# A change to a kernel

A Trainium2 kernel in Tile for eight cores. Each change is traced through the code before it is run; then its result is given, and at the end why.

## The inputs

From the reference program:

~~~python
kernel_name = 'mk_seq_preln_d1_jaxref_r4_0e1c33'
~~~

The reference program's inputs, by name, type and shape, before any split over the cores:

~~~text
L0_attn_x: bfloat16 [4, 2048, 256]
L0_attn_Wq: bfloat16 [256, 256]
L0_attn_Wm: bfloat16 [256, 256]
L0_attn_W1: bfloat16 [256, 512]
L0_attn_W2: bfloat16 [512, 256]
L0_attn_g1: bfloat16 [256]
L0_attn_b1: bfloat16 [256]
L0_attn_g2: bfloat16 [256]
L0_attn_b2: bfloat16 [256]
L0_ffn_sim_matrix: bfloat16 [256, 8]
L0_ffn_gates: bfloat16 [8]
L0_ffn_q_proj: bfloat16 [8, 256, 128]
L0_ffn_k_proj: bfloat16 [8, 256, 128]
L0_ffn_v_proj: bfloat16 [8, 256, 128]
L0_ffn_o_proj: bfloat16 [8, 128, 256]
~~~

## The kernel

This version passes the check below.

~~~python
import numpy as np
import ml_dtypes
import concourse.bass as bass
from concourse import library_config, mybir
from concourse.libnrt import PhysicalAddress, get_dma_mask_from_physical, logical_to_physical_core_id
BF = mybir.dt.bfloat16
F32 = mybir.dt.float32
U32 = mybir.dt.uint32
ET = mybir.EngineType
AF = mybir.ActivationFunctionType
OP = mybir.AluOpType
AX = mybir.AxisListType
LN_EPS = 1e-5
ATTN_EPS = 1e-6
NORM_EPS = 1e-12
def input_shard_spec():
    return {"L0_attn_x": (("core_a", "core_b"), None, None)}
def _phys(node, lg):
    return logical_to_physical_core_id(lg % 128, node, trn_type="TRN2")
def _route(arm, rank):
    node = arm.node_id_4 & 1
    src = _phys(node, arm.logical)
    dst = _phys(node, arm.logical - arm.logical % 8 + rank)
    pa = PhysicalAddress.from_phys(dst)
    return dict(pid=pa.pnc, routing_id=arm.pa.rid, dma_engine_mask=get_dma_mask_from_physical(src, dst))
def _incs_at_zero(arm):
    node = arm.node_id_4 & 1
    base = arm.logical
    return sum(
        bin(get_dma_mask_from_physical(_phys(node, base + q), _phys(node, base))).count("1")
        for q in range(1, 8)
    )
def kernel(tc, ins, outs):
    nc = tc.nc
    out = outs[0]
    V, A, T, G, S = nc.vector, nc.scalar, nc.tensor, nc.gpsimd, nc.sync
    eye = np.eye(128, dtype=np.float32)
    jm = np.full((128, 128), 1.0 / 256, np.float32)
    blk = np.kron(np.eye(4, dtype=np.float32), np.ones((32, 32), np.float32))
    cst_np = np.concatenate([eye, eye - jm, -jm, blk, np.ones((128, 2), np.float32)], 1)
    cst_d = nc.inline_tensor(cst_np.astype(ml_dtypes.bfloat16), name="cst_tab")
    low = np.where(np.tril(np.ones((128, 128))) > 0, 0.0, -1e30)
    dm_np = np.stack([np.concatenate([low, np.full((128, 128), -1e30 if hh == 0 else 0.0)], 1) for hh in range(2)])
    dm_d = nc.inline_tensor(dm_np.astype(ml_dtypes.bfloat16), name="dm_tab")
    NC_ = cst_np.shape[1]
    with (
        tc.sbuf_pool(name="w", bufs=1) as wp,
        tc.sbuf_pool(name="tmp", bufs=2) as tp,
        tc.psum_pool(name="ps", bufs=2) as pp,
    ):
        def psA(dt=F32, shape=(128, 1024)):
            return pp.tile(list(shape), dt, tag="A", bufs=2, name="psA")
        def psB(dt=F32, shape=(128, 512)):
            return pp.tile(list(shape), dt, tag="B", bufs=3, name="psB")
        def psL(dt=F32, shape=(128, 512)):
            return pp.tile(list(shape), dt, tag="L", bufs=1, name="psL")
        xin = ins["L0_attn_x"]
        x = wp.tile([128, 8, 256], BF, name="x", tag="s3")
        hs = S.partition_id() % 2
        xv = xin[0].rearrange("(i h p) c -> p h i c", h=2, p=128)
        for ch in range(2):
            S.dma_start(
                out=x[:, ch * 4:ch * 4 + 4],
                in_=xv[:, bass.ds(hs, 1), ch * 4:ch * 4 + 4].rearrange("p h i c -> p (h i) c"),
            )
        cst = wp.tile([128, NC_], BF, name="cst")
        A.dma_start(out=cst[:], in_=cst_d[:, :])
        wq = wp.tile([128, 2, 256], BF, name="wq")
        A.dma_start(out=wq[:], in_=ins["L0_attn_Wq"].rearrange("(k p) n -> p k n", p=128))
        wm = wp.tile([128, 2, 256], BF, name="wm")
        S.dma_start(out=wm[:], in_=ins["L0_attn_Wm"].rearrange("(k p) n -> p k n", p=128))
        w2 = wp.tile([128, 4, 256], BF, name="w2")
        S.dma_start(out=w2[:], in_=ins["L0_attn_W2"].rearrange("(k p) n -> p k n", p=128))
        rows = wp.tile([128, 4, 256], BF, name="rows")
        for n, nm in enumerate(["g1", "g2", "b1", "b2"]):
            S.dma_start(out=rows[:, n], in_=ins["L0_attn_" + nm][:].partition_broadcast(128))
        w1 = wp.tile([128, 2, 512], BF, name="w1")
        S.dma_start(out=w1[:], in_=ins["L0_attn_W1"].rearrange("(k p) n -> p k n", p=128))
        sim = wp.tile([128, 2, 8], BF, name="sim")
        S.dma_start(out=sim[:], in_=ins["L0_ffn_sim_matrix"].rearrange("(p k) e -> p k e", k=2))
        gts = wp.tile([128, 8], BF, name="gts")
        S.dma_start(out=gts[:], in_=ins["L0_ffn_gates"][:].partition_broadcast(128))
        pw = []
        for nm in ["k_proj", "v_proj", "q_proj"]:
            w = wp.tile([128, 8, 2, 128], BF, name="w" + nm)
            S.dma_start(out=w[:], in_=ins["L0_ffn_" + nm].rearrange("e (p k) d -> p e k d", k=2))
            pw.append(w)
        wk, wv, wqp = pw
        wo = wp.tile([128, 8, 256], BF, name="wo")
        S.dma_start(out=wo[:], in_=ins["L0_ffn_o_proj"].rearrange("e d c -> d e c"))
        dmb = wp.tile([128, 2, 128], BF, name="dmb")
        S.dma_start(out=dmb[:].rearrange("p s c -> p (s c)"), in_=dm_d[bass.ds(hs, 1)].rearrange("h p c -> p (h c)"))
        G.load_library(library_config.all_libraries[10])
        A.preload_act_table_set("natural_log_exp_and_others")
        ident = cst[:, 0:128]
        cdiag = cst[:, 128:256]
        coff = cst[:, 256:384]
        bmask = cst[:, 384:512]
        bmask1 = cst[:, 384:513]
        VO = 512
        CW = 512 + 512
        kvs_r = wp.tile([128, 2, 129], F32, name="kvs_r")
        kvb = wp.tile([128, 2, CW], BF, name="kvb")
        kvr = wp.tile([128, 2, CW], BF, name="kvr")
        recv = wp.tile([128, 8, 8, 256], BF, name="recv")
        eps = wp.tile([128, 2], F32, name="eps")
        V.memset(eps[:, 0:1], LN_EPS)
        V.memset(eps[:, 1:2], ATTN_EPS)
        wdr = [tc.dram_tile([32, 128], BF, name=f"wdr{ch}") for ch in range(2)]
        def rsqrt(o, i, bias=None):
            if bias is None:
                A.activation(out=o, in_=i, func=AF.Ln)
            else:
                A.activation(out=o, in_=i, func=AF.Ln, bias=bias)
            r = A.activation(out=o, in_=o, func=AF.Exp, scale=-0.5)
            return getattr(r, "ins", r)
        with (
            tc.collective(replica_groups=[list(range(8))], shared_outs=[kvs_r[:], kvr[:], recv[:]], sems=11) as cc,
        ):
            wu = wp.tile([128, 512], BF, name="wu")
            V.memset(wu[:], 1.0)
            def warm(o, n):
                for _ in range(n):
                    T.matmul(o, lhsT=wu[:, 0:128], rhs=wu[:, 0:o.shape[-1]], start=True, stop=True, skip_group_check=True)
            mq = psL(F32, (128, 2, 256))
            warm(mq[:].rearrange("p m n -> p (m n)"), 8)
            for m in range(2):
                for k in range(2):
                    T.matmul(mq[:, m], lhsT=cdiag if k == m else coff, rhs=wq[:, k], start=(k == 0), stop=(k == 1))
            wqc = wp.tile([128, 2, 256], BF, name="wqc")
            A.copy(out=wqc[:], in_=mq[:])
            mv0 = wp.tile([128, 8, 2], F32, name="mv0")
            rs0 = wp.tile([128, 8], F32, name="rs0")
            xT = wp.tile([128, 2, 1024], BF, name="xT", tag="s1")
            vq = wp.tile([128, 8, 2, 130], BF, name="vq", tag="s4")
            V.memset(vq[:, :, :, 128:130], 1.0)
            feat = wp.tile([128, 8, 256], BF, name="feat", tag="s2")
            fT = wp.tile([128, 2, 1024], BF, name="fT")
            y = wp.tile([128, 8, 256], F32, name="y")
            ones = wp.tile([128, 128], BF, name="ones")
            G.memset(ones[:], 1.0)
            iot = wp.tile([128, 4, 8], U32, name="iot")
            for e in range(8):
                G.memset(iot[:, :, e], e)
            bsum = wp.tile([128, 256], F32, name="bsum")
            def stats0(ch):
                for it in range(ch * 4, ch * 4 + 4):
                    st = tp.tile([128, 6], F32, name="st", bufs=4)
                    V.bn_stats(out=st[:], in_=x[:, it])
                    V.bn_aggr(out=mv0[:, it], in_=st[:])
            def rstd0(ch):
                cs = slice(ch * 4, ch * 4 + 4)
                rsqrt(rs0[:, cs], mv0[:, cs, 1], eps[:, 0:1])
            def xtr(ch):
                xtp = psB(BF, (128, 2, 512))
                for j in range(4):
                    for k in range(2):
                        T.transpose(xtp[:, k, j * 128:(j + 1) * 128], x[:, ch * 4 + j, k * 128:(k + 1) * 128], ident)
                (A.copy if ch == 0 else V.tensor_copy)(out=xT[:, :, ch * 512:(ch + 1) * 512], in_=xtp[:])
            def qmm(ch):
                qs = []
                for j2 in range(2):
                    qp = psA(F32, (128, 4, 256)) if ch == 1 else (psB if j2 == 0 else psL)(F32, (128, 2, 256))
                    for j in range(2):
                        it = ch * 4 + j2 * 2 + j
                        for k in range(2):
                            T.matmul(qp[:, j], lhsT=xT[:, k, it * 128:(it + 1) * 128], rhs=wqc[:, k], start=(k == 0), stop=(k == 1))
                    qs.append(qp)
                return qs
            exs = [tp.tile([128, 4, 256], BF, name="ex") for _ in range(2)]
            def qexp(ch, qs):
                for j in range(4):
                    A.activation(out=exs[ch][:, j], in_=qs[j // 2][:, j % 2], func=AF.Exp, scale=rs0[:, ch * 4 + j:ch * 4 + j + 1])
            def qval(ch, qs, j, on_act):
                it = ch * 4 + j
                o = vq[:, it, :, 0:128]
                i_ = qs[j // 2][:, j % 2].rearrange("p (g d) -> p g d", g=2)
                if on_act:
                    A.activation(out=o, in_=i_, func=AF.Copy, scale=rs0[:, it:it + 1])
                else:
                    V.tensor_scalar(out=o, in0=i_, scalar1=rs0[:, it:it + 1], scalar2=None, op0=OP.mult)
            def qfeat(ch):
                cs = slice(ch * 4, ch * 4 + 4)
                ex = exs[ch]
                V.tensor_scalar(out=ex[:], in0=ex[:], scalar1=1.0, scalar2=None, op0=OP.min)
                V.scalar_tensor_tensor(
                    out=feat[:, cs].rearrange("p t (g d) -> p t g d", g=2), in0=vq[:, cs, :, 0:128], scalar=1.0,
                    in1=ex[:].rearrange("p t (g d) -> p t g d", g=2), op0=OP.add, op1=OP.max)
            def kvacc(ch):
                for it in range(ch * 4, ch * 4 + 4):
                    for g in range(2):
                        T.matmul(kvp[:, g * 129:(g + 1) * 129], lhsT=feat[:, it, g * 128:(g + 1) * 128], rhs=vq[:, it, g, 0:129],
                                 start=(it == 0 and g == 0), stop=(it == 7), skip_group_check=True)
            def ftr(ch):
                ftp = psB(BF, (128, 2, 512))
                for j in range(4):
                    for g in range(2):
                        T.transpose(ftp[:, g, j * 128:(j + 1) * 128], feat[:, ch * 4 + j, g * 128:(g + 1) * 128], ident)
                return ftp
            def xplus(it):
                G.tensor_tensor(out=y[:, it], in0=x[:, it], in1=bsum[:], op=OP.add)
            def mkbase(it):
                xn = tp.tile([128, 256], F32, name="xn")
                V.tensor_scalar(out=xn[:], in0=x[:, it], scalar1=mv0[:, it, 0:1], scalar2=rs0[:, it:it + 1], op0=OP.subtract, op1=OP.mult)
                G.tensor_tensor(out=y[:, it], in0=xn[:], in1=y[:, it], op=OP.add)
            G.tensor_tensor(out=bsum[:], in0=rows[:, 2], in1=rows[:, 3], op=OP.add)
            for it in range(8):
                xplus(it)
            xtr(0)
            stats0(0)
            xtr(1)
            rstd0(0)
            q0 = qmm(0)
            stats0(1)
            qexp(0, q0)
            rstd0(1)
            q1 = qmm(1)
            for j in range(4):
                qval(0, q0, j, False)
            qexp(1, q1)
            qval(1, q1, 0, False)
            qval(1, q1, 1, False)
            qval(1, q1, 2, True)
            qval(1, q1, 3, True)
            qfeat(0)
            wmT = wp.tile([128, 2, 256], BF, name="wmT")
            wtp = psB(BF, (128, 2, 256))
            for m in range(2):
                for k in range(2):
                    T.transpose(wtp[:, m, k * 128:(k + 1) * 128], wm[:, k, m * 128:(m + 1) * 128], ident)
            A.copy(out=wmT[:], in_=wtp[:])
            kvp = psB()
            warm(kvp[:], 8)
            kvacc(0)
            ftp0 = ftr(0)
            junk = wp.tile([128, 256], BF, name="junk")
            rsum = wp.tile([128, 6], F32, name="rsum")
            wmcg = wp.tile([128, 2, 256], BF, name="wmcg")
            w2cg = wp.tile([128, 4, 256], BF, name="w2cg")
            wsrc = [(wm[:, n], wmcg[:, n]) for n in range(2)] + [(w2[:, n], w2cg[:, n]) for n in range(4)]
            for n in range(1):
                A.activation(out=junk[:], in_=wsrc[n][0], func=AF.Copy, scale=-1.0 / 256, accum_out=rsum[:, n:n + 1])
            A.copy(out=fT[:, :, 0:512], in_=ftp0[:])
            wf = wp.tile([128, 2, 512], BF, name="wf", tag="s5")
            qfeat(1)
            kvacc(1)
            kvs = wp.tile([128, 2, 129], F32, name="kvs")
            V.tensor_tensor(out=kvs[:], in0=kvp[:, 0:258].rearrange("p (g d) -> p g d", g=2), in1=bmask1.unsqueeze(1).to_broadcast([128, 2, 129]), op=OP.mult)
            for arm in tc.SwitchCoreId([ET.Pool], n=256):
                cc.remote_dma(kvs_r[:], kvs[:], remote_sem=cc.sems[0], **_route(arm, (arm.logical % 8) ^ 1))
            ftp1 = ftr(1)
            A.copy(out=fT[:, :, 512:1024], in_=ftp1[:])
            for k in range(2):
                wfp = psB()
                for m in range(2):
                    T.matmul(wfp[:], lhsT=wmT[:, m, k * 128:(k + 1) * 128], rhs=w1[:, m], start=(m == 0), stop=(m == 1))
                A.copy(out=wf[:, k], in_=wfp[:])
            for n in range(1, 6):
                A.activation(out=junk[:], in_=wsrc[n][0], func=AF.Copy, scale=-1.0 / 256, accum_out=rsum[:, n:n + 1])
            sq = wp.tile([128, 2, 8], BF, name="sq")
            V.tensor_tensor(out=sq[:], in0=sim[:], in1=sim[:], op=OP.mult)
            snp = psL()
            for k in range(2):
                T.matmul(snp[:, 0:8], lhsT=ones[:], rhs=sq[:, k], start=(k == 0), stop=(k == 1))
            sg = wp.tile([128, 8], F32, name="sg")
            V.tensor_scalar(out=sg[:], in0=gts[:], scalar1=-80.0, scalar2=None, op0=OP.max)
            for n in range(3):
                V.tensor_scalar(out=wsrc[n][1], in0=wsrc[n][0], scalar1=rsum[:, n:n + 1], scalar2=None, op0=OP.add)
            cc.wait_inc(cc.sems[0], 16, acquire=[kvs_r[:]])
            kvbd = wp.tile([128, 2, 128], BF, name="kvbd")
            ksum = wp.tile([128, 2], F32, name="ksum")
            ksbd = wp.tile([128, 2, 128], BF, name="ksbd")
            V.tensor_tensor(out=ksum[:], in0=kvs[:, :, 128], in1=kvs_r[:, :, 128], op=OP.add)
            for g in range(2):
                V.tensor_scalar(out=ksbd[:, g], in0=bmask, scalar1=ksum[:, g:g + 1], scalar2=None, op0=OP.mult)
            V.tensor_tensor(out=kvbd[:], in0=kvs[:, :, 0:128], in1=kvs_r[:, :, 0:128], op=OP.add)
            for n in range(3, 6):
                V.tensor_scalar(out=wsrc[n][1], in0=wsrc[n][0], scalar1=rsum[:, n:n + 1], scalar2=None, op0=OP.add)
            for it in range(8):
                mkbase(it)
            msgT = [wp.tile([128, 2, 512], BF, name=f"msgT{ch}") for ch in range(2)]
            hT = [wp.tile([128, 4, 512], BF, name=f"hT{ch}", tag=f"s{ch + 1}") for ch in range(2)]
            def linden(ch):
                tk = slice(ch * 512, ch * 512 + 512)
                if ch == 0:
                    dps = [psB()[:] for _ in range(2)]
                else:
                    d2 = psA(F32, (128, 2, 512))
                    dps = [d2[:, g] for g in range(2)]
                for g in range(2):
                    T.matmul(dps[g], lhsT=ksbd[:, g], rhs=fT[:, g, tk], start=True, stop=True)
                dens = []
                for g in range(2):
                    den = tp.tile([128, 512], F32, name="den")
                    A.activation(out=den[:], in_=dps[g], func=AF.Ln, bias=eps[:, 1:2])
                    A.activation(out=den[:], in_=den[:], func=AF.Exp, scale=-1.0)
                    dens.append(den)
                return dens
            def linnum(ch, dens):
                tk = slice(ch * 512, ch * 512 + 512)
                nps = psA(F32, (128, 2, 512))
                if ch == 0:
                    warm(nps[:, 0], 8)
                for g in range(2):
                    T.matmul(nps[:, g], lhsT=kvbd[:, g], rhs=fT[:, g, tk], start=True, stop=True)
                for g in range(2):
                    V.tensor_tensor(out=msgT[ch][:, g], in0=nps[:, g], in1=dens[g][:], op=OP.mult)
            def mlp1(ch, jj):
                hp = psA(F32, (128, 2, 512))
                for j2 in range(2):
                    j4 = jj * 2 + j2
                    for k in range(2):
                        T.matmul(hp[:, j2], lhsT=wf[:, k, j4 * 128:(j4 + 1) * 128], rhs=msgT[ch][:, k], start=(k == 0), stop=(k == 1))
                if jj == 0 or ch == 1:
                    A.activation(out=hT[ch][:, jj * 2:jj * 2 + 2], in_=hp[:], func=AF.Relu)
                else:
                    V.tensor_scalar(out=hT[ch][:, jj * 2:jj * 2 + 2], in0=hp[:], scalar1=0.0, scalar2=None, op0=OP.max)
            ss = wp.tile([128, 2, 8], F32, name="ss")
            rr = wp.tile([128, 2, 8], F32, name="rr")
            mv2 = wp.tile([128, 8, 2], F32, name="mv2")
            rs2 = wp.tile([128, 8], F32, name="rs2")
            def half(i0, n, q, ps, on_act):
                ch = i0 // 4
                pc = ps(F32, (128, n, 256))
                if ch == 0:
                    warm(pc[:].rearrange("p u c -> p (u c)"), 1)
                src, wt, nk = (msgT[ch], wmcg, 2) if q == 0 else (hT[ch], w2cg, 4)
                for u in range(n):
                    j = i0 % 4 + u
                    for k in range(nk):
                        T.matmul(pc[:, u], lhsT=src[:, k, j * 128:(j + 1) * 128], rhs=wt[:, k], start=(k == 0), stop=(k == nk - 1))
                for p in range(0, n, 2):
                    for u in range(p, p + 2):
                        A.activation(out=junk[:], in_=pc[:, u], func=AF.Square, scale=1.0 / 16, accum_out=ss[:, q, i0 + u:i0 + u + 1])
                    last = rsqrt(rr[:, q, i0 + p:i0 + p + 2], ss[:, q, i0 + p:i0 + p + 2], eps[:, 0:1])
                    for u in range(p, p + 2):
                        it = i0 + u
                        tt = tp.tile([128, 256], F32, name="tt", bufs=4)
                        if on_act:
                            A.activation(out=tt[:], in_=pc[:, u], func=AF.Copy, scale=rr[:, q, it:it + 1])
                            G.tensor_tensor(out=tt[:], in0=tt[:], in1=rows[:, q], op=OP.mult)
                        else:
                            V.scalar_tensor_tensor(out=tt[:], in0=pc[:, u], scalar=rr[:, q, it:it + 1], in1=rows[:, q], op0=OP.mult, op1=OP.mult)
                        (G if q == 0 else V).tensor_tensor(out=y[:, it], in0=tt[:], in1=y[:, it], op=OP.add)
                    if q == 1:
                        for u in range(p, p + 2):
                            st = tp.tile([128, 6], F32, name="st", bufs=4)
                            V.bn_stats(out=st[:], in_=y[:, i0 + u])
                            V.bn_aggr(out=mv2[:, i0 + u], in_=st[:])
                return last
            wrt = wp.tile([128, 8, 8], BF, name="wrt")
            qT = wp.tile([128, 1024], BF, name="qT", tag="s5")
            wb = wp.tile([128, 2, 32, 128], BF, name="wb")
            bc = [128, 4, 8]
            zs = [wp.tile([128, 4, 256], BF, name=f"z{ch}") for ch in range(2)]
            zns = [wp.tile([128, 4], F32, name=f"zn{ch}") for ch in range(2)]
            rzs = [wp.tile([128, 4, 8], F32, name=f"rz{ch}") for ch in range(2)]
            zTs = [wp.tile([128, 2, 512], BF, name=f"zT{ch}") for ch in range(2)]
            Ls = [wp.tile([128, 4, 8], F32, name=f"L{ch}") for ch in range(2)]
            m8s = [wp.tile([128, 4, 8], F32, name=f"m8{ch}") for ch in range(2)]
            mfx = wp.tile([128, 2, 4, 8, 32], BF, name="mfx", tag="s3")
            G.memset(mfx[:], 0.0)
            mfs = [mfx[:, ch, :, :, 0] for ch in range(2)]
            def rstd2(i0, n):
                rsqrt(rs2[:, i0:i0 + n], mv2[:, i0:i0 + n, 1], eps[:, 0:1])
            nm2 = wp.tile([128, 8], F32, name="nm2")
            def zmk(it):
                if it < 4:
                    V.tensor_scalar(out=zs[it // 4][:, it % 4], in0=y[:, it], scalar1=mv2[:, it, 0:1], scalar2=rs2[:, it:it + 1], op0=OP.subtract, op1=OP.mult)
                else:
                    V.scalar_tensor_tensor(out=nm2[:, it:it + 1], in0=mv2[:, it, 0:1], scalar=-1.0, in1=rs2[:, it:it + 1], op0=OP.mult, op1=OP.mult)
                    A.activation(out=zs[it // 4][:, it % 4], in_=y[:, it], func=AF.Identity, scale=rs2[:, it:it + 1], bias=nm2[:, it:it + 1])
            def znorm(ch):
                cs = slice(ch * 4, ch * 4 + 4)
                zn = zns[ch]
                V.scalar_tensor_tensor(out=zn[:], in0=mv2[:, cs, 1], scalar=256.0, in1=rs2[:, cs], op0=OP.mult, op1=OP.mult)
                V.tensor_tensor(out=zn[:], in0=zn[:], in1=rs2[:, cs], op=OP.mult)
                V.tensor_scalar(out=zn[:], in0=zn[:], scalar1=NORM_EPS * NORM_EPS, scalar2=None, op0=OP.max)
            def znorm2(ch):
                rsqrt(zns[ch][:], zns[ch][:])
                V.tensor_tensor(out=rzs[ch][:], in0=zns[ch][:].unsqueeze(2).to_broadcast(bc), in1=rn[:].unsqueeze(1).to_broadcast(bc), op=OP.mult)
            psl = {}
            def zpair(pr):
                ch = pr // 2
                if pr % 2 == 0:
                    psl[ch] = psL()
                rstd2(pr * 2, 2)
                ztp = psB(BF, (128, 2, 256))
                warm(ztp[:, 0].bitcast(F32), 4)
                for u in range(2):
                    zmk(pr * 2 + u)
                if pr % 2 == 1:
                    znorm(ch)
                    znorm2(ch)
                for u in range(2):
                    j = (pr % 2) * 2 + u
                    zk = zs[ch][:, j].rearrange("p (c k) -> p k c", k=2)
                    for k in range(2):
                        T.transpose(ztp[:, k, u * 128:(u + 1) * 128], zk[:, k], ident)
                o = (pr % 2) * 256
                A.copy(out=zTs[ch][:, :, o:o + 256], in_=ztp[:])
                for u in range(2):
                    j = (pr % 2) * 2 + u
                    for k in range(2):
                        T.matmul(psl[ch][:, 256 + j * 8:256 + (j + 1) * 8], lhsT=zTs[ch][:, k, j * 128:(j + 1) * 128], rhs=sim[:, k], start=(k == 0), stop=(k == 1))
            def logits(ch):
                lp = psl[ch]
                L, m8 = Ls[ch], m8s[ch]
                key = tp.tile([128, 4, 8], F32, name="key")
                ku = key[:].bitcast(U32)
                vt = tp.tile([128, 4], F32, name="vt")
                def top():
                    for j in range(4):
                        V.max(out=m8[:, j], in_=key[:, j])
                return [
                    lambda: V.tensor_tensor(out=L[:], in0=lp[:, 256:288].rearrange("p (t e) -> p t e", e=8), in1=rzs[ch][:], op=OP.mult),
                    lambda: V.tensor_tensor(out=L[:], in0=L[:], in1=sg[:].unsqueeze(1).to_broadcast(bc), op=OP.subtract),
                    lambda: V.scalar_tensor_tensor(out=ku, in0=L[:].bitcast(U32), scalar=0xFFFFFFF8, in1=iot[:], op0=OP.bitwise_and, op1=OP.bitwise_or),
                    top,
                    lambda: V.scalar_tensor_tensor(out=vt[:], in0=m8[:, :, 0], scalar=0.0, in1=m8[:, :, 2], op0=OP.is_le, op1=OP.mult),
                    lambda: V.tensor_tensor(out=mfs[ch], in0=key[:], in1=vt[:].unsqueeze(2).to_broadcast(bc), op=OP.is_gt),
                ]
            gas = [wp.tile([128, 4, 8], F32, name=f"ga{ch}") for ch in range(2)]
            def weights1(ch):
                gx = tp.tile([128, 4], F32, name="gx")
                V.tensor_scalar(out=gx[:], in0=m8s[ch][:, :, 0], scalar1=0.0, scalar2=None, op0=OP.max)
                V.scalar_tensor_tensor(out=gas[ch][:], in0=Ls[ch][:], scalar=0.0, in1=gx[:].unsqueeze(2).to_broadcast(bc), op0=OP.max, op1=OP.subtract)
                A.activation(out=gas[ch][:], in_=gas[ch][:], func=AF.Exp)
            def weights2(ch):
                ga = gas[ch]
                V.tensor_tensor(out=ga[:], in0=ga[:], in1=mfs[ch], op=OP.mult)
                gs = tp.tile([128, 4], F32, name="gs")
                V.reduce_sum(out=gs[:], in_=ga[:], axis=AX.X)
                V.reciprocal(out=gs[:], in_=gs[:])
                V.tensor_tensor(out=wrt[:, ch * 4:ch * 4 + 4], in0=ga[:], in1=gs[:].unsqueeze(2).to_broadcast(bc), op=OP.mult)
            def weights3(ch):
                wtp_ = psB(BF, (128, 128))
                T.transpose(wtp_[0:32, :], wrt[:, ch * 4:ch * 4 + 4].rearrange("p t e -> p (t e)"), ident)
                wts = tp.tile([32, 128], BF, name="wts")
                V.tensor_copy(out=wts[:], in_=wtp_[0:32, :])
                S.dma_start(out=wdr[ch][:, :], in_=wts[:])
                S.dma_start(out=wb[:, ch].rearrange("p r q -> p (r q)"), in_=wdr[ch][:, :].rearrange("r q -> (r q)").partition_broadcast(128))
            zms = [tp.tile([128, 8, 2, 512], BF, name="zm") for _ in range(2)]
            mr = wp.tile([128, 2, 2, 512], BF, name="mr", tag="s4")
            mrs = [mr[:, ch] for ch in range(2)]
            def maskrows(ch):
                mp = [psB(), psB()]
                for eh in range(2):
                    for j in range(4):
                        T.matmul(mp[eh][:, j * 128:(j + 1) * 128], lhsT=mfx[:, ch, j, eh * 4:eh * 4 + 4].rearrange("p e r -> p (e r)"), rhs=ident, start=True, stop=True)
                for eh in range(2):
                    A.copy(out=mrs[ch][:, eh], in_=mp[eh][:])
            def mask(ch, ep):
                zT, zm = zTs[ch], zms[ch]
                if ep == 0:
                    mp = psB()
                    for j in range(4):
                        T.matmul(mp[:, j * 128:(j + 1) * 128], lhsT=mfx[:, ch, j, 0, 0:1].to_broadcast([128, 128]), rhs=ident, start=True, stop=True)
                    maskrows(ch)
                    V.tensor_tensor(out=zm[:, 0], in0=zT[:], in1=mp[:].unsqueeze(1).to_broadcast([128, 2, 512]), op=OP.mult)
                for e in range(max(1, 2 * ep), 2 * ep + 2):
                    mbs = tp.tile([128, 512], BF, name="mbs", bufs=4)
                    G.partition_broadcast(mbs[:], mrs[ch][32 * (e % 4):32 * (e % 4) + 1, e // 4])
                    V.tensor_tensor(out=zm[:, e], in0=zT[:], in1=mbs[:].unsqueeze(1).to_broadcast([128, 2, 512]), op=OP.mult)
            kvps = {}
            def kv(ch, ep):
                zm = zms[ch]
                if ep == 0:
                    ab_ = psA()
                    kvps[ch] = (ab_[:, 0:512], ab_[:, 512:1024].rearrange("p (j d) -> p j d", j=4), ab_)
                    if ch == 0:
                        for _ in range(4):
                            T.matmul(kvps[ch][0], lhsT=wu[:, 0:128], rhs=zTs[ch][:, 1], start=True, stop=True, skip_group_check=True)
                kp, vp, _ = kvps[ch]
                for e in (2 * ep, 2 * ep + 1):
                    for k in range(2):
                        T.matmul(kp, lhsT=wk[:, e, k], rhs=zm[:, e, k], start=(e == 0 and k == 0), stop=(e == 7 and k == 1))
                        for j in range(4):
                            T.matmul(vp[:, j], lhsT=zm[:, e, k, j * 128:(j + 1) * 128], rhs=wv[:, e, k],
                                     start=(e == 0 and k == 0 and j == 0), stop=(e == 7 and k == 1), skip_group_check=True)
            def kvsend(ch):
                A.copy(out=kvb[:, ch], in_=kvps[ch][2][:])
                for arm in tc.SwitchCoreId([ET.Pool], n=256):
                    cc.remote_dma(kvr[:, ch], kvb[:, ch], remote_sem=cc.sems[1 + ch], **_route(arm, (arm.logical % 8) ^ 1))
            scale = 1.0 / float(np.sqrt(128.0))
            def qproj(ch, t0, t1):
                zm = zms[ch]
                qp2 = psB()
                a_, b_ = t0 * 128, t1 * 128
                for e in range(8):
                    for k in range(2):
                        T.matmul(qp2[:, a_:b_], lhsT=wqp[:, e, k], rhs=zm[:, e, k, a_:b_], start=(e == 0 and k == 0), stop=(e == 7 and k == 1))
                A.activation(out=qT[:, ch * 512 + a_:ch * 512 + b_], in_=qp2[:, a_:b_], func=AF.Copy, scale=scale)
            def run(steps):
                for f in steps:
                    f()
            def weave(a, b, every):
                b = list(b)
                for n, f in enumerate(a):
                    f()
                    if n % every == every - 1 and b:
                        b.pop(0)()
                return b
            A.activation(out=sg[:], in_=sg[:], func=AF.Exp, scale=-1.0)
            V.tensor_scalar(out=sg[:], in0=sg[:], scalar1=1.0, scalar2=None, op0=OP.add)
            V.reciprocal(out=sg[:], in_=sg[:])
            rn = wp.tile([128, 8], F32, name="rn")
            V.tensor_scalar(out=rn[:], in0=snp[:, 0:8], scalar1=NORM_EPS * NORM_EPS, scalar2=None, op0=OP.max)
            rsqrt(rn[:], rn[:])
            d0 = linden(0)
            linnum(0, d0)
            d1 = linden(1)
            mlp1(0, 0)
            linnum(1, d1)
            half(0, 2, 0, psB, False)
            mlp1(0, 1)
            half(2, 2, 0, psB, True)
            half(0, 2, 1, psB, False)
            last = half(2, 2, 1, psB, False)
            zpair(0)
            zpair(1)
            run(logits(0))
            for ep in range(4):
                mask(0, ep)
            with tc.issue_after(last):
                mlp1(1, 0)
                mlp1(1, 1)
                half(4, 4, 0, psA, True)
                half(4, 4, 1, psA, True)
            weights1(0)
            weights2(0)
            weights3(0)
            def vv(src, j):
                o = VO + (j % 4) * 128
                return (kvb if src == 0 else kvr)[:, j // 4, o:o + 128]
            ov = out.rearrange("b (i h p) c -> h p i b c", h=2, p=128)
            state = {}
            def stage_s(i):
                q = qT[:, i * 128:(i + 1) * 128]
                sps, nms = [], []
                if i < 4:
                    n = (i + 1) * 128
                    sp = psB(F32, (128, 2, 256)) if i < 2 else psA(F32, (128, 2, 512))
                    for s_ in range(2):
                        kb = kvb if s_ == 0 else kvr
                        T.matmul(sp[:, s_, 0:n], lhsT=q, rhs=kb[:, 0, 0:n], start=True, stop=False, skip_group_check=True)
                        mm = T.matmul(sp[:, s_, n - 128:n], lhsT=ident, rhs=dmb[:, s_], start=False, stop=True, skip_group_check=True)
                    views = [(sp[:, :, 0:n], lambda P: P[:, :, 0:n], AX.XY)]
                else:
                    n = (i - 3) * 128
                    views = []
                    for s_ in range(2):
                        sp = psA(F32, (128, 2, 512))
                        kb = kvb if s_ == 0 else kvr
                        T.matmul(sp[:, 0], lhsT=q, rhs=kb[:, 0, 0:512], start=True, stop=True)
                        T.matmul(sp[:, 1, 0:n], lhsT=q, rhs=kb[:, 1, 0:n], start=True, stop=False, skip_group_check=True)
                        mm = T.matmul(sp[:, 1, n - 128:n], lhsT=ident, rhs=dmb[:, s_], start=False, stop=True, skip_group_check=True)
                        views.append((sp[:].rearrange("p a b -> p (a b)")[:, 0:512 + n], lambda P: P[:].rearrange("p a b -> p (a b)")[:, 0:512 + n], AX.X))
                nm = tp.tile([128, 2], F32, name="nm", bufs=4)
                for u, (sv, _, ax) in enumerate(views):
                    V.reduce_max(out=nm[:, u:u + 1], in_=sv, axis=ax, negate=True)
                if len(views) == 2:
                    V.tensor_tensor(out=nm[:, 0:1], in0=nm[:, 0:1], in1=nm[:, 1:2], op=OP.min)
                l = tp.tile([128, 2], F32, name="l", bufs=4)
                Ps = []
                for u, (sv, pv, _) in enumerate(views):
                    P = tp.tile([128, 2, 512], BF, name="P", bufs=4)
                    A.activation(out=pv(P), in_=sv, func=AF.Exp, bias=nm[:, 0:1], accum_out=l[:, u:u + 1])
                    Ps.append(P)
                state[i] = dict(P=Ps, l=l, mm=getattr(mm, "ins", mm))
            def stage_t(i):
                Ps = state[i]["P"]
                if i < 4:
                    groups = [[(Ps[0][:, s_, j * 128:(j + 1) * 128], vv(s_, j)) for s_ in range(2) for j in range(i + 1)]]
                else:
                    groups = [[(Ps[s_][:, j // 4, (j % 4) * 128:(j % 4 + 1) * 128], vv(s_, j)) for j in range(i + 1)] for s_ in range(2)]
                pts = []
                for bl in groups:
                    ptp = psB(BF, (128, 8, 128))
                    for n, (pb, _) in enumerate(bl):
                        T.transpose(ptp[:, n], pb, ident)
                    PT = tp.tile([128, 8, 128], BF, name="PT", bufs=3)
                    A.copy(out=PT[:, 0:len(bl)], in_=ptp[:, 0:len(bl)])
                    pts.append(PT)
                po = psL(F32, (128, 128))
                allb = [(pts[g][:, n], vb) for g, bl in enumerate(groups) for n, (_, vb) in enumerate(bl)]
                for n, (pt, vb) in enumerate(allb):
                    T.matmul(po[:], lhsT=vb, rhs=pt, start=(n == 0), stop=(n == len(allb) - 1))
                state[i]["po"] = po
            def stage_f(i):
                st = state[i]
                l = st["l"]
                oT = tp.tile([128, 128], BF, name="oT")
                V.tensor_copy(out=oT[:], in_=st["po"][:])
                os_ = tp.tile([128, 8, 128], BF, name="os_")
                t = i % 4
                V.tensor_tensor(out=os_[:], in0=oT[:].unsqueeze(1).to_broadcast([128, 8, 128]), in1=wb[:, i // 4, t * 8:t * 8 + 8], op=OP.mult)
                rl = tp.tile([128, 1], F32, name="rl")
                if i >= 4:
                    V.tensor_tensor(out=rl[:], in0=l[:, 0:1], in1=l[:, 1:2], op=OP.add)
                    V.reciprocal(out=rl[:], in_=rl[:])
                else:
                    V.reciprocal(out=rl[:], in_=l[:, 0:1])
                fp = psB()
                for e in range(8):
                    T.matmul(fp[:, 0:256], lhsT=os_[:, e], rhs=wo[:, e], start=(e == 0), stop=(e == 7))
                st["fp"], st["rl"] = fp, rl
            def stage_o(i):
                st = state[i]
                V.scalar_tensor_tensor(out=recv[:, 0, i], in0=st["fp"][:, 0:256], scalar=st["rl"][:], in1=y[:, i], op0=OP.mult, op1=OP.add)
            def stage_x(i):
                sem = cc.sems[10 - i]
                for arm in tc.SwitchCoreId([ET.Pool, ET.SP], n=256):
                    r = arm.logical % 8
                    if r != 0:
                        cc.remote_dma(recv[:, r, i], recv[:, 0, i], remote_sem=sem, **_route(arm, 0))
                    else:
                        cc.wait_inc(sem, _incs_at_zero(arm), acquire=[recv[:, 1:, i]])
                        for h_ in range(2):
                            S.dma_start(out=ov[h_][:, i], in_=recv[:, h_::2, i])
            def weights(ch):
                weights1(ch)
                weights2(ch)
                weights3(ch)
            def play(prog, send=True):
                for op in prog.split():
                    i = int(op[1:])
                    if op[0] == "s":
                        stage_s(i)
                        state["mm"] = state[i]["mm"]
                    elif op[0] == "t":
                        stage_t(i)
                    else:
                        with tc.issue_after(state["mm"]):
                            stage_f(i)
                        stage_o(i)
                        stage_x(i)
            zpair(2)
            zpair(3)
            run(logits(1))
            for ep in range(4):
                kv(0, ep)
            kvsend(0)
            qproj(0, 0, 4)
            for ep in range(4):
                mask(1, ep)
            cc.wait_inc(cc.sems[1], 16, acquire=[kvr[:, 0]])
            play("s3")
            kv(1, 0)
            play("s2 t3")
            kv(1, 1)
            kv(1, 2)
            kv(1, 3)
            kvsend(1)
            qproj(1, 3, 4)
            cc.wait_inc(cc.sems[2], 16, acquire=[kvr[:, 1]])
            play("s7")
            weights(1)
            qproj(1, 0, 3)
            play("t2 f3 s6 t7 f2 s5 t6 f7 s1 t5 f6 s4 t1 f5 s0 t4 f1 t0 f4 f0")
~~~

## The check

Each version is built for the chip and then run in the instruction-level simulator with its race detector on. The run must end, and the outputs must be finite and agree with the reference within bounds. A version can fail by a data race, a semaphore race, a deadlock, NaN or inf, wrong values, a read of memory that it has not written, or a refusal by the build. The simulator fills memory that was never written with NaN and refuses most reads of bytes that still belong to an earlier tile. Tile gives a tile its slot at its first write; tiles of one tag take their slots in the order in which the code first writes them, while other ready work may be reordered; a deadlock over slots is found when the kernel is built.

## Change 1, to the kernel above

~~~diff
--- before.py
+++ after.py
@@ -657,4 +657,4 @@
             play("s7")
             weights(1)
             qproj(1, 0, 3)
-            play("t2 f3 s6 t7 f2 s5 t6 f7 s1 t5 f6 s4 t1 f5 s0 t4 f1 t0 f4 f0")
+            play("t2 f3 s1 s6 t7 f2 t1 s5 t6 f7 f1 s4 s0 t5 f6 t0 f5 t4 f0 f4")
~~~

### Trace

1. There is one hunk, the string given to the last `play`.
 - Before: `t2 f3 s6 t7 f2 s5 t6 f7 s1 t5 f6 s4 t1 f5 s0 t4 f1 t0 f4 f0`.
 - After: `t2 f3 s1 s6 t7 f2 t1 s5 t6 f7 f1 s4 s0 t5 f6 t0 f5 t4 f0 f4`.
 - Tags touched: `P` (4), `l` and `nm` (4), `PT` (3), `oT`, `os_` and `rl` (2), PSUM `A` (2), `B` (3), `L` (1); also the order of `cc.sems[10 - i]` and the `state["mm"]` that each f is queued behind.

2. Completeness. With s3, s2, t3, s7 played earlier, each index 0..7 gets exactly one s, t and f, in that order: s1 t1 f1, s6 t6 f6, s5 t5 f5, s4 t4 f4, s0 t0 f0. Every `state[i]` key is set before it is read.

3. Inputs of the moved stages. s1 reads `qT[:,128:256]`, written by `qproj(0,0,4)`, and `kvb`/`kvr` half 0, after the wait on `cc.sems[1]`. f1 reads `wb[:,0]` from `weights3(0)` and `y[:,1]`. All of these come before the string in the code.

4. Tag `P`: are five tiles wanted at once? s3 is #0, s2 #1, s7 #2 and #3, s1 #4, s6 #5 and #6. t3 and t2 free #0 and #1 for #4 and #5. At #6 the slots hold s7's two, s1's one and s6's first, so #6 needs a release that stands later, in t7. t7's first group reads only `Ps[0]`, #2, and needs nothing from s6. Its transposes need one `B` slot. Ahead in `B` are t2's ptp (freed by a copy), f3's fp (freed by `stage_o`) and s1's sp (freed by the exp into #4, which has a slot). So #2 is released and #6 proceeds.

5. A second excess comes at s0. t1 and t6 free s1 and s6, leaving s5's #7 and #8 and s4's #9 and #10; s0's #11 makes five. The release is t5's group 0. s0's sp holds a `B` slot while its exp waits, so does t5 still get one? f7's and f1's fp precede it and leave through `stage_o`, so two slots remain for t5's two ptp. Its first transposes release #7 without any copy having to run. No cycle forms.

6. Tag `L` has one slot. The t order is 3,2,7,1,6,5,0,4 and the f order is identical. t1's po waits for f7's `V.tensor_copy(out=oT[:]...)`, which stands after t6; t6's po waits for f1's copy. f7's copy needs only t7's po and an `oT` slot. `issue_after` holds instructions on the matmul's engine, so this Vector copy is not held.

7. Queuing edges. f3's fp follows s7's mm, f2 follows s6, f7 and f1 follow s5, and f6, f5, f0 and f4 follow s0. Could s5's mm depend on f7? It needs `A` slots from s6's exps, hence t7's transposes; f7 is not on that path. Could s0's mm depend on f6? Its `B` predecessors are f7's and f1's fp, queued behind s5, so f6 is not on the path either. `os_`: f1 needs f2's fp, f6 needs f7's, and both are queued behind earlier matmuls.

8. `PT` and `l`. t6's two PT fit beside t1's, as t7's go with its po; t5's follow t1's po. `l` holds s2, s7, s1, s6 at s6 once f3 is done; s7, s1, s6, s5 after f2; s6, s5, s4, s0 after f7 and f1. Each is exactly four. `nm` dies at the exps, sooner.

9. PSUM bits: s1 and s0 put both halves in one bank, each opened with `start=True`. The Trainium skill (PSUM — Partial Sum Buffer) says such a start clears the whole bank's bits. Half 0 has taken its mask matmul before half 1 starts, so no sum stays open. Banks: 2×2 + 3 + 1 = 8.

10. Semaphores and DMA. Index 1 still uses sem 9, index 4 sem 6; each is waited on once with a count for that index alone. All ranks follow one order, and rank 0's wait needs nothing from rank 0. Each `recv[:, :, i]` slice is separate, and each index has its own semaphore, `cc.sems[10 - i]`, so no wait can take another index's increments.

11. Forecast: the riskiest new access is the exp of s0 or s6 into a fifth `P`. It is closed by transposes of t5 and t7, which depend on neither and have `B` slots. Both rest on the builder letting later ready work pass; the `L` chain t3, t2, f3 already needs that. No fault follows from the printed lines, so a pass is expected, with a slot deadlock as the remaining risk.

Verdict before the run: it passes the check (chance of passing: 82 in 100).

### Result

The version passed the check.

## Why change 1 passed

A near version deadlocked:

~~~text
concourse.bass_interp.DeadlockException: Deadlock detected!
Tile psL_2713 (needed by I-2714, InstMatmult from kernel.py::588) is waiting for a slot of tag 'L' of pool 'ps' (bufs=1); all of that tag's slots are held by psL_2352.
Tile rl_3515 (needed by I-3516, InstTensorTensor from kernel.py::600) is waiting for a slot of tag 'rl' (without tag= or offset=, a tile's tag is its name) of pool 'tmp' (bufs=2); all of that tag's slots are held by rl_2749, rl_3121.
[cut]
~~~

From that version to this one:

~~~diff
--- before.py
+++ after.py
@@ -658,3 +658,3 @@
             weights(1)
             qproj(1, 0, 3)
-            play("t2 f3 s1 s6 t7 f2 t1 s0 s5 f1 t6 f7 t0 s4 t5 f6 f0 t4 f5 f4")
+            play("t2 f3 s1 s6 t7 f2 t1 s5 t6 f7 f1 s4 s0 t5 f6 t0 f5 t4 f0 f4")
~~~

Eight `po` tiles pass through the one slot of tag `L`, so this is where the reordering could most easily have broken. `stage_t` writes `po`, and only `V.tensor_copy(out=oT[:], in_=st["po"][:])` in `stage_f` frees it. The rule the check gives is that tiles of one tag are first written in code order. The t order and the f order must therefore agree wherever slots run short. Here both are 3, 2, 7, 1, 6, 5, 0, 4. The slot that t1 needs is freed by f7's copy, and f7's `oT` comes before f1's.

The near version has `t7 f2 t1 s0 s5 f1 t6 f7`: `po` goes 7 then 1, but `oT` goes 1 then 7. t1's `po` waits for f7's copy. f7's `oT` must follow f1's, and f1's copy reads t1's `po`. That is a cycle.

The message fits, though it names no stage and is cut. Likely psL_2352 is t7's `po` and psL_2713 is t1's. Likely rl_2749 and rl_3121 belong to f1 and f7, whose `rl` needs only `l`. rl_3515, needed by an InstTensorTensor, is then f6's, since only `if i >= 4` adds into `rl`. The `rl` wait is a consequence. The changed string puts `t6 f7 f1` in that place.

On a chip. No chip run of this version is shown, and a pass in the simulator leaves that open.

The trace in hindsight. Step 6 decided it: one slot of `L`, and "the f order is identical". It also showed that f7's copy is not held by `issue_after`, which holds only instructions on the matmul's engine. It did not say what a swapped order would do; the near run supplies that. Recounted: the fifth `P` cases in steps 4 and 5, the four `l` tiles at each point in step 8, and the eight banks in step 9 all hold. Step 8 is incomplete on `PT`: with three slots, t1's po makes room for only the first of t5's two, and the second also waits for t6's po, which closes no cycle. Step 11 ranked the fifth `P` as riskiest, while the near run broke at `L`. Its open doubt, that the builder lets later ready work pass, is settled for this build by the pass.

To carry over. When a software pipeline's stage string is reordered, compare the order in which a one-slot tag is filled with the order in which the releasing stages first write their own tiles. Two stages swapped between those orders can close a slot cycle.
